# A change to a kernel

A Trainium2 kernel in raw Bass. Each change is traced through the code before it is run; then its result is given, and at the end why.

## The inputs

From the reference program:

~~~python
kernel_name = 'mk_adaln_d2_jaxref_r4_6a6db6'
~~~

The reference program's inputs, by name, type and shape:

~~~text
L0_attn_x: float32 [4, 1024, 256]
L0_attn_Wk: float32 [4, 128, 256]
L0_attn_Wq: float32 [4, 128, 256]
L0_attn_Wv: float32 [4, 128, 256]
L0_attn_W_out: float32 [256, 512]
L0_attn_b_out: float32 [256]
L0_ffn_weight: float32 [256, 256]
L0_ffn_bias: float32 [256]
L0_c: float32 [4, 256]
L0_wmod: float32 [256, 1536]
L1_attn_in_proj_w: float32 [256, 1024]
L1_attn_conv_w: float32 [512, 1, 4]
L1_attn_conv_b: float32 [512]
L1_attn_x_proj_w: float32 [512, 33]
L1_attn_dt_proj_w: float32 [1, 512]
L1_attn_dt_proj_b: float32 [512]
L1_attn_A_log: float32 [512, 16]
L1_attn_D_param: float32 [512]
L1_attn_c_proj_w: float32 [512, 256]
L1_ffn_wf: float32 [256, 256]
L1_ffn_uf: float32 [256, 256]
L1_ffn_bf: float32 [256]
L1_ffn_wi: float32 [256, 256]
L1_ffn_ui: float32 [256, 256]
L1_ffn_bi: float32 [256]
L1_ffn_wc: float32 [256, 256]
L1_ffn_uc: float32 [256, 256]
L1_ffn_bc: float32 [256]
L1_ffn_wo: float32 [256, 256]
L1_ffn_uo: float32 [256, 256]
L1_ffn_bo: float32 [256]
L1_ffn_in_c: float32 [256]
L1_c: float32 [4, 256]
L1_wmod: float32 [256, 1536]
~~~

## The kernel

This version passes the check below. Parts that the changes do not touch are left out, as marked.

~~~python
from collections import namedtuple
from contextlib import ExitStack
import concourse.bass as bass
from concourse import mybir
F32 = mybir.dt.float32
BF16 = mybir.dt.bfloat16
I32 = mybir.dt.int32
ALU = mybir.AluOpType
ACT = mybir.ActivationFunctionType
AX = mybir.AxisListType
P = 128
B, T, E = 4, 1024, 256
KE = E // P
J = T // P
# ... lines 15 to 18 left out
DI, NS = 512, 16
KD = DI // P
TAPS = 4
BLOCK = 32
HALF = 512
EPS = 1e-5
NEG = -1e30
GATES = ["f", "i", "c", "o"]
VEC = {"conv": 0, "convb": 16, "dtb": 20, "D": 24, "bf": 28, "bi": 30, "bc": 32, "c0": 34, "dtw": 36, "dtx": 40}
ROWVECS = [(0, 2), (0, 3), (0, 4), (0, 5), (1, 2), (1, 5)]
GA0, SB0, CB0, GB0, GA1, GB1 = range(6)
# ... lines 30 to 46 stand in the diff
def beside(other, main, due=0.0):
    for w in main:
        due += 0.7 if w is None else w
        while due >= 1:
            due -= 1
            next(other, None)
    for _ in other:
        pass
def build(nc, d):
    with ExitStack() as ctx:
        def sb(name, shape, dt=F32):
            return ctx.enter_context(nc.sbuf_tensor(name, shape, dt))
        names = LOADS + STORES + START + ATTENTION + MAMBA + RECURRENT + END
        S = namedtuple("S", names)(*[ctx.enter_context(nc.semaphore(n)) for n in names])
        ln = {site: LN(*[ctx.enter_context(nc.semaphore(site + "_" + n)) for n in LN._fields]) for site in SITES}
        fin_in = [ctx.enter_context(nc.semaphore(f"fin_in{i}")) for i in range(B)]
        ds = bass.ds
        pe, act, dve, pool, sp = nc.tensor, nc.scalar, nc.vector, nc.gpsimd, nc.sync
        ps = ctx.enter_context(nc.psum_tensor("ps", [P, 8, HALF], F32))
        wqT = sb("wqT", [P, HEADS, KE, DV])
        wkT = sb("wkT", [P, HEADS, KE, DV])
        wvT = sb("wvT", [P, HEADS, KE, DV])
        woT = sb("woT", [P, HEADS, E])
        ffnT = sb("ffnT", [P, KE, E])
        inw = sb("inw", [P, KE, 2 * DI])
        xpw = sb("xpw", [P, KD, 2 * NS])
        dtcol = sb("dtcol", [P, KD, P])
        cpw = sb("cpw", [P, KD, E])
        gw = {g: sb("gw" + g, [P, KE, E]) for g in GATES}
        gu = {g: sb("gu" + g, [P, KE, E]) for g in GATES}
        vecs = sb("vecs", [P, 64])
        negA = sb("negA", [P, KD, NS])
        bias_rows = sb("bias_rows", [P, 3, E])
# ... lines 80 to 86 stand in the diff
        rowmod = sb("rowmod", [P, 4, E])
        rowmod1 = sb("rowmod1", [P, 1, E])
        gbias = sb("gbias", [P, E])
        xres = sb("xres", [P, J, E])
        cT = sb("cT", [P, KE, T])
        norm = {c: (sb("stats" + c, [P, J, 6]), sb("mv" + c, [P, J, 2]), sb("veps" + c, [P, J]), sb("rstd" + c, [P, J]))
                for c in "AB"}
        amax = sb("amax", [P, J * E // BLOCK])
        qsc = sb("qsc", [P, J * E // BLOCK])
        qinv = sb("qinv", [P, J * E // BLOCK])
# ... lines 97 to 103 stand in the diff
            used[0] += n
            assert used[0] <= arena.shape[1], used[0]
            return arena[:, o:o + n]
        def v32(a):
            return a.rearrange("p (n b) -> p n b", b=BLOCK)
        def rows_view(a):
            return a.rearrange("p (j e) -> p j e", e=E)
        hA_flat = carve(KE * T)
        hA = hA_flat.rearrange("p (k t) -> p k t", k=KE)
        after_hB = 2 * T + KD * (T + TAPS - 1) + 4
        xb_flat = carve(KD * (T + TAPS - 1) + 4)
        xb_pad = xb_flat[:, :KD * (T + TAPS - 1)].rearrange("p (k t) -> p k t", k=KD)
# ... lines 116 to 132 stand in the diff
                 "c": xb_flat[:, 2 * T:4 * T].rearrange("p (k t) -> p k t", k=KE)}
        hnB, hB, tmpB = rows_view(R[2]), R[3].rearrange("p (k t) -> p k t", k=KE), rows_view(R[4])
        qT, kT = R[4][:, 0:T], R[4][:, T:2 * T]
        xin, xrow = rows_view(hA_flat), rows_view(sz_flat[:, 2 * T:4 * T])
        vs = sz_flat[:, 0:T].rearrange("p (g v) -> p g v", v=P)
        prob = sz_flat[:, T:2 * T]
        xd_flat = sz_flat[:, 0:2 * T]
# ... lines 140 to 143 left out
        modr = arena[0:B, after_hB + 24 * E:after_hB + 30 * E].rearrange("b (v e) -> b v e", e=E)
        msgn = R[1][0:B, 0:6 * E].rearrange("b (v e) -> b v e", e=E)
        wn, wqd, wscr = (xb_flat[:, 2 * E * i:2 * E * (i + 1)] for i in range(3))
        maskf = R[0][:, 0:HEADS * P].rearrange("p (h m) -> p h m", h=HEADS)
        dt_flat = dt.rearrange("p k t -> p (k t)")
        pxs = [rows_view(a) for a in (sz_flat[:, 0:2 * T], R[2], R[4])] + [pxA]
        xrs = [rows_view(a) for a in (sz_flat[:, 2 * T:4 * T], R[3], dt_flat[:, 0:2 * T])] + [xres]
        gates1 = dt_flat[:, 2 * T:2 * T + B * E].rearrange("p (b e) -> p b e", b=B)
# ... lines 152 to 160 stand in the diff
        def two(a, q):
            return a[:, 2 * q:2 * q + 2, :]
        def two_rows(bank):
            return ps[:, bank, :].rearrange("p (j e) -> p j e", j=2)
        def vec(name, i=0):
            return vecs[:, VEC[name] + i:VEC[name] + i + 1]
        units = [(half, i) for half in range(2) for i in range(B)]
        on_dve = (5, 7)
        def rows_of(t, half):
            return t[:, half * J // 2:(half + 1) * J // 2, :]
        def sp_gate1(b):
# ... lines 172 to 177 stand in the diff
            sp.dma_start(wm[:, 0, :, :], d["wmod"][:, 0, :, :]).then_inc(S.cin_in, 16)
            sp.dma_start(wm[:, 1, :, :], d["wmod"][:, 1, :, :]).then_inc(S.wmod1_in, 16)
            sp.dma_start(vecs[:, 0:44], d["vecs"]).then_inc(S.small_in, 16)
            sp.dma_start(negA[:], d["A_log"]).then_inc(S.small_in, 16)
            sp.dma_start(wn.rearrange("p (j e) -> p j e", e=E), d["ffn_w"]).then_inc(S.small_in, 16)
            sp.dma_start(xrow, d["x"][0:1, :, :].rearrange("o (p j) e -> p (o j) e", j=J)).then_inc(S.xrow_in, 16)
            sp.wait_ge(S.modrow_step, 11)
            sp.dma_start(mod_d[:, 0:4, :], modr[:, 0:4, :]).then_inc(S.mod0_out, 16)
            sp.dma_start(mod_d[:, 4:6, :], modr[:, 4:6, :]).then_inc(S.mod1_out, 16)
            sp.wait_ge(S.mod0_out, 16)
            sp.wait_ge(S.mod1_out, 16)
            sp.dma_start(rowmod[:], mod_d[0:1, 0:4, :].broadcast_to([P, 4, E])).then_inc(S.rowmod_in, 16)
            sp_gate1(0)
            for b in range(B - 1):
                if b == 0:
                    sp.wait_ge(ln["ln1"].hn, 2)
# ... lines 194 to 199 stand in the diff
                sp.dma_start(rowmod[:], mod_d[b + 1:b + 2, 0:4, :].broadcast_to([P, 4, E])).then_inc(S.rowmod_in, 16)
                sp.wait_ge(S.resA, 4 * b + 4)
                sp.dma_start(xr_d[b:b + 1, :, :].rearrange("o (p j) e -> p (o j) e", j=J), xres[:]).then_inc(S.xr_out, 16)
# ... lines 203 to 208 stand in the diff
            for i in range(B - 1):
                sp.dma_start(pxs[i], px_d[i].rearrange("(p j) e -> p j e", j=J)).then_inc(fin_in[i], 16)
                if i < B - 2:
                    sp.dma_start(xrs[i], xr_d[i].rearrange("(p j) e -> p j e", j=J)).then_inc(fin_in[i], 16)
            sp.wait_ge(S.resA, 4 * B)
            sp.dma_start(xrs[B - 2], xr_d[B - 2].rearrange("(p j) e -> p j e", j=J)).then_inc(fin_in[B - 2], 16)
            for i in range(B):
                sp.dma_start(gates1[:, i, :], mod_d[i:i + 1, GB1, :].broadcast_to([P, E])).then_inc(fin_in[i], 16)
            for n, (half, i) in enumerate(units):
                sp.wait_ge(S.fin_sum, n + 1)
                sp.dma_start(rows_of(d["out"][i].rearrange("(p j) e -> p j e", j=J), half),
                             rows_of(xrs[i], half)).then_inc(S.out, 16)
            sp.wait_ge(S.out, 16 * len(units))
        def pe_ln(site, hn, banks, b):
            L = ln[site]
# ... lines 224 to 249 left out
        def pe_rest_of_start():
# ... lines 251 to 254 left out
            for n in range(0, len(ROWVECS), 2):
                bank = 6 + n // 2 % 2
# ... lines 257 to 277 left out
        def pe_chain_b(b):
# ... lines 279 to 283 left out
            for h, dil in enumerate(DILATION):
                L = J // dil
# ... lines 286 to 332 left out
            for q in range(4):
                for j in (2 * q, 2 * q + 1):
                    hs = [h for h in range(HEADS) if j % DILATION[h] == 0]
                    for h in hs:
                        L = J // DILATION[h]
# ... lines 338 to 355 left out
            if b == 0:
                pe.wait_ge(S.ffnT, 1)
            for q in range(4):
                for j in (2 * q, 2 * q + 1):
                    for k in range(KE):
                        x = pe.matmul(ps[:, q, (j % 2) * E:(j % 2 + 1) * E], hB[:, k, j * P:(j + 1) * P],
                                      ffnT[:, k, :], start=(k == 0), stop=(k == KE - 1))
# ... lines 363 to 385 stand in the diff
            else:
                pe.wait_ge(S.px, 4 * b)
            pe.wait_ge(ln["ln3"].out, 4 * b + 4)
            for kd in range(KD):
                for c in range(2):
                    i = kd * 2 + c
                    if i >= 4:
                        pe.wait_ge(S.xc_init, 8 * b + i - 3)
                    for k in range(KE):
# ... lines 395 to 404 stand in the diff
                for c in range(2):
                    x = pe.matmul(ps[:, 4 + c, :], dtcol[:, kd, :], xc[:, kd, c * HALF:(c + 1) * HALF],
                                  start=(kd == 0), stop=(kd == KD - 1))
            x.then_inc(S.dtx_mm, 1)
            for kd in range(KD):
                for c in range(2):
                    x = pe.matmul(ps[0:2 * NS, 6 + c, :], xpw[:, kd, :], xc[:, kd, c * HALF:(c + 1) * HALF],
# ... lines 412 to 463 stand in the diff
                for j in (2 * q, 2 * q + 1):
                    for kd in range(KD):
                        x = pe.matmul(ps[:, 6 + q % 2, (j % 2) * E:(j % 2 + 1) * E], y2T[:, kd, j:T:J], cpw[:, kd, :],
                                      start=(kd == 0), stop=(kd == KD - 1))
                    if j % 2 == 0:
                        yield
                x.then_inc(S.cp_mm, 1)
# ... lines 471 to 474 left out
            for g in "fic":
                for mt_ in range(KE):
                    for c in range(2):
                        if n >= 2:
                            pe.wait_ge(S.g_ev, 12 * b + n - 1)
# ... lines 480 to 485 left out
                        x.then_inc(S.g_mm, 1)
                        n += 1
                        yield
            for q in range(4):
                if q < 2:
                    pe.wait_ge(S.g_ev, 12 * b + 11 + q)
                else:
                    pe.wait_ge(S.px, 4 * b + q - 1)
# ... lines 494 to 497 left out
                x.then_inc(S.px_mm, 1)
                yield
        def pe_program():
            first = pe_chain_b(0)
# ... lines 502 to 505 left out
            pe.wait_ge(S.cin_in, 32)
# ... lines 507 to 523 left out
        def act_ln(site, dst, banks, layer, col, b):
            L = ln[site]
# ... lines 526 to 532 left out
            for jh in range(2):
                for k in range(KE):
                    act.wait_ge(L.mm, 4 * b + n + 1)
                    out = dst[:, k, :].rearrange("e (p j) -> e j p", j=J)[:, jh * 4:(jh + 1) * 4, :]
                    act.activation(out, ps[:, banks[n % len(banks)], :].rearrange("e (j p) -> e j p", j=4), ACT.Identity,
                                   bias=mod_[:, col + k:col + k + 1],
                                   scale=mod_[:, col + 2 + k:col + 3 + k]).then_inc(L.out, 1)
# ... lines 540 to 547 left out
        def act_chain_b(b):
            yield 4
            yield from act_ln("ln1", hB, (0, 1, 2, 3), 0, 0, b)
            for h, dil in enumerate(DILATION):
                L = J // dil
# ... lines 553 to 567 left out
                act.activation(att[h], bankpair(2, n), ACT.Copy).then_inc(S.att_ev, 1)
# ... lines 569 to 575 left out
            for n in range(4):
                act.wait_ge(S.xd_mm, 4 * b + n + 1)
                act.activation(hB[:, n // 2, n % 2 * HALF:(n % 2 + 1) * HALF], ps[:, 2 + n, :], ACT.Copy).then_inc(S.xdT, 1)
# ... lines 579 to 584 left out
            if b:
                act.wait_ge(S.xr_out, 16 * b)
                act.wait_ge(ln["ln4"].out, 4 * b)
            act.activation(xres[:], xrow, ACT.Copy).then_inc(S.xres, 1)
        def act_mamba(b):
            if b == 0:
                act.wait_ge(S.ffnT, 1)
                act.wait_ge(S.mod0_out, 16)
                act.wait_ge(S.mod1_out, 16)
            else:
                act.wait_ge(S.px_out, 16 * b)
                act.wait_ge(S.c_new, b)
            for kd in range(KD):
                for c in range(2):
                    i = kd * 2 + c
                    act.wait_ge(S.xb_mm, 8 * b + i + 1)
                    act.activation(xb_pad[:, kd, TAPS - 1 + c * HALF:TAPS - 1 + (c + 1) * HALF], ps[:, 4 + i % 4, :],
# ... lines 602 to 619 stand in the diff
                act.activation(u[:, kd, :], dtx, ACT.Abs, bias=vec("dtb", kd), scale=vec("dtw", kd)).then_inc(S.dt_abs, 1)
            act.wait_ge(S.dt_abs, 4 * b + 4)
            for kd in (0, 2):
                act.activation(u[:, kd:kd + 2, :], u[:, kd:kd + 2, :], ACT.Exp, scale=-1.0).then_inc(S.sp_exp, 1)
# ... lines 624 to 662 stand in the diff
                act.wait_ge(ln["ln1"].hn, 2 * b + 4)
            yield from act_ln("ln4", hA, (6, 7), 1, 4, b)
            n = 0
            for g in "fic":
                for mt_ in range(KE):
                    for c in range(2):
                        yield
                        act.wait_ge(S.g_mm, 12 * b + n + 1)
                        act.activation(gates[g][:, mt_, c * HALF:(c + 1) * HALF], ps[:, 6 + n % 2, :],
                                       ACT.Tanh if g == "c" else ACT.Sigmoid, bias=vec("b" + g, mt_)).then_inc(S.g_ev, 1)
# ... lines 673 to 676 left out
        def act_program():
            for t, n in ((wqT, "wqT"), (wkT, "wkT"), (wvT, "wvT"), (woT, "woT")):
                act.dma_start(t[:], d[n]).then_inc(S.attn_in, 16)
            act.dma_start(bias_rows[:], d["bias_rows"].rearrange("(o a) e -> o a e", o=1).broadcast_to([P, 3, E])).then_inc(S.attn_in, 16)
            act.dma_start(inw[:], d["inw"]).then_inc(S.rest_in, 16)
            act.dma_start(xpw[:], d["xpw"]).then_inc(S.rest_in, 16)
            act.dma_start(cpw[:], d["cpw"]).then_inc(S.rest_in, 16)
            for g in GATES:
                act.dma_start(gw[g][:], d["w" + g]).then_inc(S.rest_in, 16)
                act.dma_start(gu[g][:], d["u" + g]).then_inc(S.rest_in, 16)
            first = act_chain_b(0)
            act.wait_ge(S.cin_in, 32)
            act.activation(cTin[:], cTin[:], ACT.Silu).then_inc(S.silu_c, 1)
# ... lines 690 to 702 left out
        def dve_row_stats(site, chain, src, b):
            L = ln[site]
# ... lines 705 to 716 left out
        def dve_ln(site, chain, src, hn, layer, b):
            L = ln[site]
            yield from dve_row_stats(site, chain, src, b)
            _, mv, _, rstd = norm[chain]
# ... lines 721 to 743 left out
        def dve_quantise(src, out, nblk, scr, step, at):
# ... lines 745 to 758 left out
            dve.tensor_scalar(scr, scr, 1.0, 1.5 * 2 ** 20, ALU.max, ALU.mult).then_inc(step, 1)
            yield 1.5
            dve.wait_ge(step, at + 6)
            dve.tensor_tensor(out, src, scr, ALU.add).then_inc(step, 1)
            yield 1.5
            dve.wait_ge(step, at + 7)
            dve.tensor_tensor(out, out, scr, ALU.subtract).then_inc(step, 1)
            yield 1.5
            dve.wait_ge(step, at + 8)
            dve.tensor_tensor(out, out, sc_b, ALU.mult).then_inc(step, 1)
        def dve_rest_of_start():
            dve.wait_ge(S.mask_step, 13)
            dve.wait_ge(S.ident, 1)
            dve.tensor_copy(identB[:], identF[:]).then_inc(S.masks_bf, 1)
            dve.tensor_copy(masks[:], maskf).then_inc(S.masks_bf, 1)
# ... lines 774 to 782 left out
            dve.tensor_scalar(msgn, modr, 0.0, 2.0, ALU.is_ge, ALU.mult).then_inc(S.modrow_step, 1)
            dve.wait_ge(S.modrow_step, 1)
            dve.tensor_scalar(msgn, msgn, -1.0, None, ALU.add).then_inc(S.modrow_step, 1)
            dve.wait_ge(S.modrow_step, 2)
            dve.tensor_scalar(modr[:, CB0, :], modr[:, CB0, :], 1.0, None, ALU.add).then_inc(S.modrow_step, 1)
            for v in (GA0, GB0, GA1, GB1):
                dve.tensor_tensor(modr[:, v, :], modr[:, v, :], msgn[:, v, :], ALU.mult).then_inc(S.modrow_step, 1)
            dve.wait_ge(S.modrow_step, 7)
            for v in (GA0, GB0, GA1, GB1):
                dve.scalar_tensor_tensor(modr[:, v, :], modr[:, v, :], 0.25, msgn[:, v, :], ALU.max,
                                         ALU.mult).then_inc(S.modrow_step, 1)
            dve.wait_ge(S.small_in, 48)
            yield from dve_quantise(v32(wn), v32(wqd), 2 * E // BLOCK, v32(wscr), S.wq_step, 0)
            dve.wait_ge(S.wq_mm, 1)
            dve.tensor_copy(ffnT[:].rearrange("p k e -> p (k e)"), ps[:, 6, :]).then_inc(S.ffnT, 1)
            yield
            dve.wait_ge(S.exp_A, 1)
            dve.tensor_scalar(negA[:], negA[:], -1.0, None, ALU.mult).then_inc(S.negA, 1)
            for k in range(KE):
# ... lines 802 to 807 stand in the diff
            dve.wait_ge(mul_done, n)
            dve.tensor_tensor(two(res, q), two(res, q), two(tmp, q), ALU.add).then_inc(add_done, 1)
        def dve_chain_b(b):
            yield 4
            dve.wait_ge(S.xin, 16 * (b + 1))
            yield from dve_ln("ln1", "B", xin, hnB, 0, b)
            for h, dil in enumerate(DILATION):
                L = J // dil
# ... lines 816 to 824 left out
                dve.tensor_scalar(smax[:, 0:L], smax[:, 0:L], -NORM, None, ALU.mult).then_inc(S.nmax, 1)
# ... lines 826 to 831 left out
                dve.tensor_tensor(vs[:, 0:L, :], bankpair(4, n).rearrange("p (g v) -> p g v", v=P),
                                  ssum[:, 0:L].unsqueeze(2).broadcast_to([P, L, P]), ALU.mult).then_inc(S.v_ev, 1)
# ... lines 834 to 842 left out
            _, mv, _, rstd = norm["B"]
# ... lines 844 to 873 left out
        def dve_mamba(b):
            if b == 0:
                dve.wait_ge(S.mod0_out, 16)
                dve.wait_ge(S.mod1_out, 16)
            else:
                dve.wait_ge(S.px_out, 16 * b)
            dve.memset(xb_pad[:, :, 0:TAPS - 1], 0.0).then_inc(S.pad, 1)
            dve.wait_ge(S.pad, b + 1)
            for pair in range(2):
                for tap in range(TAPS - 1):
                    for r in range(2):
                        kd = 2 * pair + r
                        dve.wait_ge(S.xc_init, 8 * b + kd * 2 + 2)
                        if tap:
                            dve.wait_ge(S.conv, 12 * b + 6 * pair + 2 * tap + r - 1)
                        dve.scalar_tensor_tensor(xc[:, kd, :], xb_pad[:, kd, tap:tap + T], vec("conv", kd * TAPS + tap),
                                                 xc[:, kd, :], ALU.mult, ALU.add).then_inc(S.conv, 1)
            dve.wait_ge(S.dtx, b + 1)
            for kd in range(KD):
# ... lines 893 to 910 stand in the diff
                dve.tensor_tensor(dt[:, kd, :], dt[:, kd, :], u[:, kd, :], ALU.add).then_inc(S.dt_add, 1)
# ... lines 912 to 956 stand in the diff
                    dve.wait_ge(S.gate1_in, 16 * (b + 1))
                    dve.wait_ge(S.xres, b + 1)
                dve.wait_ge(S.cp_mm, 4 * b + q + 1)
                dve_add_branch(rowmod1[:], xres, tmpA, q, 6 + q % 2, S.cp_tmp, S.resA, 4 * b + q + 1)
                yield
            dve.wait_ge(S.resA, 4 * b + 4)
# ... lines 963 to 965 left out
            for q in range(4):
                dve.wait_ge(S.px_mm, 4 * b + q + 1)
                dve.tensor_tensor(two(pxA, q), two_rows(6 + q % 2),
                                  bias_rows[:, 2:3, :].broadcast_to([P, 2, E]), ALU.add).then_inc(S.px, 1)
                if q == 0:
                    dve.wait_ge(S.g_ev, 12 * b + 12)
                    dve.tensor_tensor(cT[:], cT[:], gates["f"], ALU.mult).then_inc(S.c_f, 1)
                yield
            dve.wait_ge(S.c_f, b + 1)
            dve.wait_ge(S.i_g, b + 1)
            dve.tensor_tensor(cT[:], cT[:], gates["i"], ALU.add).then_inc(S.c_new, 1)
        def dve_program():
            first = dve_chain_b(0)
# ... lines 979 to 989 left out
            for n, (half, i) in enumerate(units):
# ... lines 991 to 993 left out
                dve.tensor_tensor(x, x, ps[:, 2 * half:2 * half + 2, :].rearrange("p q (j e) -> p (q j) e", j=2),
                                  ALU.add).then_inc(S.fin_add, 1)
            by_pool = by_dve = 0
            for n, (half, i) in enumerate(units):
                if n in (0, 3):
# ... lines 999 to 1001 left out
                    dve.tensor_tensor(g, g, gates1[:, units[m][1]:units[m][1] + 1, :].broadcast_to([P, J // 2, E]),
                                      ALU.mult).then_inc(S.fin_gate_dve, 1)
# ... lines 1004 to 1010 left out
                dve.tensor_tensor(y, y, x, ALU.add).then_inc(S.fin_sum, 1)
        def pool_rstd(site, chain, b):
            L = ln[site]
            _, _, veps, rstd = norm[chain]
            pool.wait_ge(L.veps, b + 1)
            pool.tensor_tensor(rstd[:], veps[:], neghalf[:], ALU.pow).then_inc(L.rstd, 1)
        def pool_bias_to_residual(gate, which, n):
            pool.tensor_tensor(gbias[:], rowmod[:, gate, :], bias_rows[:, which, :], ALU.mult).then_inc(S.gbias, 1)
            pool.wait_ge(S.gbias, n)
            pool.tensor_tensor(xrow, xrow, gbias[:].unsqueeze(1).broadcast_to([P, J, E]), ALU.add).then_inc(S.xbias, 1)
        def pool_start():
            pool.memset(identF[:], 0.0).then_inc(S.ident0, 1)
# ... lines 1023 to 1025 left out
            pool.affine_select(out=identF[:], in_=identF[:], compare_op=ALU.not_equal, fill=1.0, base=0,
                               pattern=[[-1, P]], channel_multiplier=1).then_inc(S.ident, 1)
            for step in range(3):
                pool.wait_ge(S.mask_step, 1 + 4 * step)
                for h, dil in enumerate(DILATION):
                    L = J // dil
                    mk = maskf[:, h, :].rearrange("p (b l) -> p b l", l=L)
                    pattern, base, mult = (([[-L, P // L], [-1, L]], 0, 1), ([[L, P // L], [0, L]], L - 1, -1),
# ... lines 1034 to 1046 stand in the diff
            pool_bias_to_residual(GA0, 0, 2 * b + 1)
        def pool_bias1(b):
            pool_rstd("ln2", "B", b)
            pool.wait_ge(S.n2a, b + 1)
            pool_bias_to_residual(GB0, 1, 2 * b + 2)
        def pool_i_g(b):
# ... lines 1053 to 1081 stand in the diff
            pool_bias1(0)
            pool_rstd("ln3", "B", 0)
            for b in range(B - 1):
                pool_mamba(b)
                pool_rstd("ln1", "B", b + 1)
                pool_bias0(b + 1)
                pool_rstd("ln4", "A", b)
                pool_bias1(b + 1)
                pool_rstd("ln3", "B", b + 1)
                pool_i_g(b)
            pool_mamba(B - 1)
            pool_rstd("ln4", "A", B - 1)
            pool_i_g(B - 1)
            for n, (half, i) in enumerate(units):
                if n not in on_dve:
                    x = rows_of(pxs[i], half)
                    pool.wait_ge(S.fin_tanh, n + 1)
                    pool.wait_ge(fin_in[i], 48 if i < B - 1 else 16)
                    pool.tensor_tensor(x, x, gates1[:, i:i + 1, :].broadcast_to([P, J // 2, E]),
                                       ALU.mult).then_inc(S.fin_gate_pool, 1)
# ... lines 1102 to 1106 left out
def layout(inputs):
# ... lines 1108 to 1113 left out
    def vec(v):
        return v.reshape(-1, P).T
# ... lines 1116 to 1148 left out
~~~

## The check

Each version is built for the chip and then run in the instruction-level simulator with its race detector on. The run must end, and the outputs must be finite and agree with the reference within bounds. A version can fail by a data race, a semaphore race, a deadlock, NaN or inf, wrong values, a read of memory that it has not written, or a refusal by the build. The simulator fills memory that was never written with NaN and refuses most reads of bytes that still belong to an earlier tile.

## Change 1, to the kernel above

~~~diff
--- before.py
+++ after.py
@@ -30,17 +30,16 @@
 COLVECS = [(0, 0, 1), (1, 0, 1), (1, 3, 4)]
 PACE = (0.7, 0.9, 1, 1)
 NQUANT = 9
-LOADS = ["cin_in", "wmod1_in", "small_in", "attn_in", "rest_in", "xin", "xrow_in", "rowmod_in", "gate1_in"]
-STORES = ["mod0_out", "mod1_out", "px_out", "xr_out"]
+LOADS = ["cin_in", "wmod1_in", "small_in", "attn_in", "rest_in", "xin", "xrow_in", "rowmod_in", "gate1_in", "brow_in", "crow_in"]
+STORES = ["mod0_out", "mod1_out", "px_out", "xr_out", "bc_out"]
 START = ["neghalf", "ident0", "ident", "mask_step", "silu_c", "modcol_mm", "modcol", "modT", "modrow_mm", "modrow",
-         "modrow_step", "masks_bf", "wq_step", "wq_mm", "ffnT", "exp_A", "negA", "c0", "dtcol", "pick"]
+         "modrow_step", "masks_bf", "wq_step", "wq_mm", "ffnT", "exp_A", "negA", "c0", "dtcol", "diagD"]
 ATTENTION = ["modTb0", "q_mm", "k_mm", "q_ev", "k_ev", "v_mm", "s_mm", "smax", "nmax", "e_ev", "rsum", "v_ev",
              "att_mm", "att_ev", "gbias", "xbias", "op_mm", "op_tmp", "res0", "n2a", "n2b", "q_step", "xd_mm", "xdT",
              "ffn_mm", "ffn_tmp", "res1", "modTb1", "xres"]
 MAMBA = ["pad", "xb_mm", "xb_cp", "xc_init", "conv", "z_mm", "z_ev", "xc_silu", "dtx_mm", "dtx", "bc_mm", "dt_abs",
-         "dt_lin", "dt_relu", "sp_exp", "sp_ln", "bc_step", "dt_add", "u", "b_row", "b_cp", "c_row", "dx", "y_add",
-         "decay", "inp", "scan", "prod", "gated"]
-RECURRENT = ["y2_mm", "y2T", "cp_mm", "cp_tmp", "resA", "g_mm", "g_ev", "px_mm", "px", "c_f", "i_g", "c_new"]
+         "dt_lin", "dt_relu", "sp_exp", "sp_ln", "bc_sb", "dt_add", "u", "y_add", "decay", "inp", "scan", "prod", "gated"]
+RECURRENT = ["cp_mm", "cp_tmp", "resA", "g_mm", "g_ev", "px_mm", "px", "c_f", "i_g", "c_new"]
 END = ["om", "fin_add", "fin_tanh", "fin_gate_pool", "fin_gate_dve", "fin_sum", "out"]
 LN = namedtuple("LN", "stats aggr veps rstd hn mm out")
 SITES = ("ln1", "ln2", "ln3", "ln4")
@@ -80,7 +79,7 @@
         identF = sb("identF", [P, P])
         identB = sb("identB", [P, P], BF16)
         masks = sb("masks", [P, HEADS, P], BF16)
-        pick = sb("pick", [96, 2 * NS + 1, P], BF16)
+        diagD = sb("diagD", [P, KD, P])
         neghalf = sb("neghalf", [P, J])
         modT = sb("modT", [P, 12, B])
         modTb = [sb(f"modTb{l}", [P, n]) for l, n in enumerate((4, 8))]
@@ -97,7 +96,7 @@
         smax = sb("smax", [P, 16])
         ssum = sb("ssum", [P, 16])
         cTin = sb("cTin", [P, 2, KE, B])
-        arena = sb("arena", [P, 29200])
+        arena = sb("arena", [P, 30800])
         used = [0]
         def carve(n):
             o = used[0]
@@ -116,17 +115,17 @@
         xc = carve(KD * T).rearrange("p (k t) -> p k t", k=KD)
         dt = carve(KD * T).rearrange("p (k t) -> p k t", k=KD)
         sz_flat = carve(J * DI)
-        sz = sz_flat.rearrange("p (g d) -> p g d", g=J)
+        sz = sz_flat.rearrange("p (k t) -> p k t", k=KD)
         ring = carve(10 * T)
-        abuf, even, odd, gbuf, bsb = (ring[:, 2 * i * T:2 * (i + 1) * T].rearrange("p (r t) -> p r t", r=2)
-                                      for i in range(5))
-        hbuf = (even, odd)
-        bc3 = carve(T // 2).bitcast(BF16)
+        R = [ring[:, 2 * i * T:2 * (i + 1) * T] for i in range(5)]
+        more_rows = carve(2 * T)
         u = xb_pad[:, :, 0:T]
-        R = [ring[:, 2 * i * T:2 * (i + 1) * T] for i in range(5)]
+        inp_at = [R[1 + i].rearrange("p (r t) -> p r t", r=2) for i in range(2)]
+        hc = R[3].rearrange("p (r t) -> p r t", r=2)
+        b_at = [R[0][:, 0:T], R[0][:, T:2 * T], more_rows[:, 0:T]]
+        c_at = [R[4][:, 0:T], R[4][:, T:2 * T], more_rows[:, T:2 * T]]
+        bc_sb = more_rows[0:2 * NS, T:2 * T]
         dtx = ring[:, 4 * T:5 * T]
-        mid, rem = ring[0:32, 8 * T:8 * T + T // 2].bitcast(BF16), ring[0:32, 9 * T:10 * T]
-        y2 = [a.rearrange("p (g d) -> p g d", g=J) for a in (xb_flat[:, 0:2 * T], R[0])]
         y2T = dt
         hnA, tmpA, pxA = rows_view(R[0]), rows_view(R[1]), rows_view(xb_flat[:, 0:2 * T])
         gates = {"f": xc[:, 0:2, :], "i": xc[:, 2:4, :],
@@ -152,9 +151,9 @@
         mod_d = nc.dram_tensor("mod_scratch", (B, 6, E), F32).ap()
         px_d = nc.dram_tensor("px_scratch", (B, T, E), F32).ap()
         xr_d = nc.dram_tensor("xr_scratch", (B, T, E), F32).ap()
+        bc_d = nc.dram_tensor("bc_scratch", (B, 2 * NS, T), F32).ap()
         yps = ps[:, 0:4, :].rearrange("p (r h) c -> p r (h c)", r=2)
-        cps = ps[:, 4:6, :].rearrange("p a c -> p (a c)")
-        bps = ps[:, 6:8, :].rearrange("p a c -> p (a c)")
+        hps = [ps[:, 4 + 2 * q:6 + 2 * q, :].rearrange("p a c -> p (a c)") for q in range(2)]
         bc_ps = ps[0:2 * NS, 6:8, :].rearrange("p a c -> p (a c)")
         def bankpair(q, n):
             return ps[:, q, 0:n] if n <= HALF else ps[:, q:q + 2, :].rearrange("p a c -> p (a c)")
@@ -172,6 +171,19 @@
             if b:
                 sp.wait_ge(S.resA, 4 * b)
             sp.dma_start(rowmod1[:], mod_d[b:b + 1, 4:5, :].broadcast_to([P, 1, E])).then_inc(S.gate1_in, 16)
+        def sp_rows(b):
+            sp.wait_ge(S.bc_sb, b + 1)
+            sp.dma_start(bc_d[b], bc_sb).then_inc(S.bc_out, 16)
+            sp.wait_ge(S.bc_out, 16 * (b + 1))
+            for p in range(KD // 2):
+                at = 64 * b + 32 * p
+                for s in range(NS):
+                    if at + 2 * s >= 6:
+                        sp.wait_ge(S.inp, at + 2 * s - 4)
+                    sp.dma_start(b_at[s % 3], bc_d[b, s:s + 1, :].broadcast_to([P, T])).then_inc(S.brow_in, 16)
+                    if at + 2 * s >= 6:
+                        sp.wait_ge(S.prod, at + 2 * s - 4)
+                    sp.dma_start(c_at[s % 3], bc_d[b, NS + s:NS + s + 1, :].broadcast_to([P, T])).then_inc(S.crow_in, 16)
         def sp_program():
             sp.dma_start(cTin[:], d["cT"]).then_inc(S.cin_in, 16)
             sp.dma_start(xin, d["x"][0:1, :, :].rearrange("o (j p) e -> p (o j) e", p=P)).then_inc(S.xin, 16)
@@ -194,6 +206,7 @@
                 else:
                     sp.wait_ge(S.px_mm, 4 * b)
                 sp.dma_start(xin, d["x"][b + 1:b + 2, :, :].rearrange("o (j p) e -> p (o j) e", p=P)).then_inc(S.xin, 16)
+                sp_rows(b)
                 sp.wait_ge(S.gated, 4 * b + 4)
                 sp.dma_start(xrow, d["x"][b + 1:b + 2, :, :].rearrange("o (p j) e -> p (o j) e", j=J)).then_inc(S.xrow_in, 16)
                 sp.wait_ge(S.res1, 4 * b + 4)
@@ -203,6 +216,7 @@
                 sp_gate1(b + 1)
                 sp.wait_ge(S.px, 4 * b + 4)
                 sp.dma_start(px_d[b:b + 1, :, :].rearrange("o (p j) e -> p (o j) e", j=J), pxA).then_inc(S.px_out, 16)
+            sp_rows(B - 1)
             sp.wait_ge(S.gated, 4 * B)
             sp.wait_ge(S.px_out, 16 * (B - 1))
             sp.wait_ge(S.xr_out, 16 * (B - 1))
@@ -363,23 +377,7 @@
                 x.then_inc(S.ffn_mm, 1)
                 yield
             yield from pe_ln("ln3", hnB, (0, 1, 2, 3), b)
-        def pe_broadcast_row(bank, row):
-            for c in range(2):
-                x = pe.matmul(ps[:, bank + c, :], pick[:, row, :], bc3[0:96, c * HALF:(c + 1) * HALF], start=True, stop=True)
-            return x
-        def pe_add_transposed(r, first):
-            for g in range(J):
-                x = pe.matmul(yps[:, r, g * P:(g + 1) * P], gbuf[:, r, g * P:(g + 1) * P], identF[:],
-                              start=first and g % 4 == 0, stop=False, is_transpose=True, skip_group_check=True)
-            return x
         def pe_mamba(b):
-            def z_rows(g):
-                if g >= 4:
-                    pe.wait_ge(S.z_ev, 8 * b + g - 3)
-                for k in range(KE):
-                    x = pe.matmul(ps[:, g % 4, :], hB[:, k, g * P:(g + 1) * P], inw[:, k, DI:2 * DI],
-                                  start=(k == 0), stop=(k == KE - 1))
-                x.then_inc(S.z_mm, 1)
             if b == 0:
                 pe.wait_ge(S.rest_in, 176)
                 pe.wait_ge(S.ffnT, 1)
@@ -395,10 +393,18 @@
                         x = pe.matmul(ps[:, 4 + i % 4, :], inw[:, k, kd * P:(kd + 1) * P], hB[:, k, c * HALF:(c + 1) * HALF],
                                       start=(k == 0), stop=(k == KE - 1))
                     x.then_inc(S.xb_mm, 1)
-            for g in range(8):
-                z_rows(g)
+            for kd in range(KD):
+                for c in range(2):
+                    i = kd * 2 + c
+                    if i >= 4:
+                        pe.wait_ge(S.z_ev, 8 * b + i - 3)
+                    for k in range(KE):
+                        x = pe.matmul(ps[:, i % 4, :], inw[:, k, DI + kd * P:DI + (kd + 1) * P],
+                                      hB[:, k, c * HALF:(c + 1) * HALF], start=(k == 0), stop=(k == KE - 1))
+                    x.then_inc(S.z_mm, 1)
             if b == 0:
                 pe.wait_ge(S.dtcol, 4)
+                pe.wait_ge(S.diagD, 4)
             pe.wait_ge(S.xc_silu, 4 * b + 4)
             pe.wait_ge(S.xc_init, 8 * b + 8)
             for kd in range(KD):
@@ -412,52 +418,25 @@
                                   start=(kd == 0), stop=(kd == KD - 1))
             x.then_inc(S.bc_mm, 1)
             for p in range(KD // 2):
-                at, rows, ybase = 64 * b + 32 * p, 32 * b + 16 * p, 68 * b + 34 * p
-                if p == 0:
-                    if b == 0:
-                        pe.wait_ge(S.pick, 4)
-                    pe.wait_ge(S.bc_step, 6 * b + 6)
-                    pe.wait_ge(S.dtx, b + 1)
-                else:
-                    pe.wait_ge(S.b_cp, rows)
-                pe_broadcast_row(6, 0).then_inc(S.b_row, 1)
-                pe.wait_ge(S.b_cp, rows + 1)
-                pe_broadcast_row(6, 1).then_inc(S.b_row, 1)
-                pe.wait_ge(S.dx, 4 * b + 2 * p + 1)
+                at = 64 * b + 32 * p
                 if p == 0:
                     pe.wait_ge(S.z_ev, 8 * b + 8)
                 else:
                     pe.wait_ge(S.gated, 4 * b + 2)
-                pe_add_transposed(0, True).then_inc(S.y_add, 1)
-                if p:
-                    pe.wait_ge(S.prod, at)
-                pe_broadcast_row(4, NS).then_inc(S.c_row, 1)
-                pe.wait_ge(S.dx, 4 * b + 2 * p + 2)
-                pe_add_transposed(1, True).then_inc(S.y_add, 1)
+                for r in range(2):
+                    for c in range(2):
+                        x = pe.matmul(yps[:, r, c * HALF:(c + 1) * HALF], diagD[:, 2 * p + r, :],
+                                      xc[:, 2 * p + r, c * HALF:(c + 1) * HALF], start=True, stop=False, skip_group_check=True)
+                x.then_inc(S.y_add, 1)
                 for s in range(NS):
-                    if s + 2 < NS:
-                        pe.wait_ge(S.b_cp, rows + s + 2)
-                        pe_broadcast_row(6, s + 2).then_inc(S.b_row, 1)
-                    pe.wait_ge(S.prod, at + 2 * s + 1)
-                    pe_add_transposed(0, False).then_inc(S.y_add, 1)
-                    pe.wait_ge(S.prod, at + 2 * s + 2)
-                    if s + 1 < NS:
-                        pe_broadcast_row(4, NS + s + 1).then_inc(S.c_row, 1)
-                    pe_add_transposed(1, False).then_inc(S.y_add, 1)
+                    for q in range(2):
+                        pe.wait_ge(S.prod, at + 2 * s + q + 1)
+                        for c in range(2):
+                            x = pe.matmul(yps[:, q, c * HALF:(c + 1) * HALF], identF[:], hc[:, q, c * HALF:(c + 1) * HALF],
+                                          start=False, stop=(s == NS - 1), skip_group_check=True)
+                        x.then_inc(S.y_add, 1)
         def pe_chain_a(b):
             pe.wait_ge(S.gated, 4 * b + 4)
-            n = 0
-            for kd in range(KD):
-                for c in range(2):
-                    if n >= 2:
-                        pe.wait_ge(S.y2T, 8 * b + n - 1)
-                    for g in range(4):
-                        x = pe.transpose(ps[:, 6 + n % 2, g * P:(g + 1) * P],
-                                         y2[kd // 2][:, 4 * c + g, (kd % 2) * P:(kd % 2 + 1) * P], identF[:])
-                    x.then_inc(S.y2_mm, 1)
-                    n += 1
-                    yield
-            pe.wait_ge(S.y2T, 8 * b + 8)
             for q in range(4):
                 if q >= 2:
                     pe.wait_ge(S.cp_tmp, 4 * b + q - 1)
@@ -602,18 +581,20 @@
                                    ACT.Copy).then_inc(S.xb_cp, 1)
                     act.activation(xc[:, kd, c * HALF:(c + 1) * HALF], ps[:, 4 + i % 4, :], ACT.Identity,
                                    bias=vec("convb", kd), scale=vec("conv", kd * TAPS + TAPS - 1)).then_inc(S.xc_init, 1)
-            def z_rows(g):
-                act.wait_ge(S.z_mm, 8 * b + g + 1)
-                act.activation(sz[:, g, :], ps[:, g % 4, :], ACT.Silu).then_inc(S.z_ev, 1)
-            for g in range(4):
-                z_rows(g)
+            def z_cols(i):
+                act.wait_ge(S.z_mm, 8 * b + i + 1)
+                act.activation(sz[:, i // 2, i % 2 * HALF:(i % 2 + 1) * HALF], ps[:, i % 4, :], ACT.Silu).then_inc(S.z_ev, 1)
+            for i in range(4):
+                z_cols(i)
             for kd in range(KD):
                 act.wait_ge(S.conv, 12 * b + 6 * (kd // 2) + 5 + kd % 2)
                 act.activation(xc[:, kd, :], xc[:, kd, :], ACT.Silu).then_inc(S.xc_silu, 1)
-            for g in range(4, 8):
-                z_rows(g)
+            for i in range(4, 8):
+                z_cols(i)
             act.wait_ge(S.dtx_mm, b + 1)
             act.activation(dtx, ps[:, 4:6, :].rearrange("p a c -> p (a c)"), ACT.Copy).then_inc(S.dtx, 1)
+            act.wait_ge(S.bc_mm, b + 1)
+            act.activation(bc_sb, bc_ps, ACT.Copy).then_inc(S.bc_sb, 1)
             act.wait_ge(S.dtx, b + 1)
             act.wait_ge(S.conv, 12 * b + 12)
             for kd in range(KD):
@@ -624,39 +605,19 @@
             for n, kd in enumerate((0, 2)):
                 act.wait_ge(S.sp_exp, 2 * b + n + 1)
                 act.activation(u[:, kd:kd + 2, :], u[:, kd:kd + 2, :], ACT.Ln, bias=1.0).then_inc(S.sp_ln, 1)
+            if b == 0:
+                act.wait_ge(S.negA, 1)
             for p in range(KD // 2):
-                at, rows, ybase = 64 * b + 32 * p, 32 * b + 16 * p, 68 * b + 34 * p
-                def copy_row(s):
-                    act.wait_ge(S.b_row, rows + s + 1)
-                    if at + 2 * s - 2 > 0:
-                        act.wait_ge(S.inp, at + 2 * s - 2)
-                    act.activation(bsb[:, s % 2, :], bps, ACT.Copy).then_inc(S.b_cp, 1)
-                def decay(q, s):
-                    if at + 2 * s + q - 1 > 0:
-                        act.wait_ge(S.scan, at + 2 * s + q - 1)
-                    act.activation(abuf[:, q, :], dt[:, 2 * p + q, :], ACT.Exp,
-                                   scale=negA[:, 2 * p + q, s:s + 1]).then_inc(S.decay, 1)
-                copy_row(0)
-                if b == 0 and p == 0:
-                    act.wait_ge(S.negA, 1)
-                act.wait_ge(S.dt_add, 4 * b + 2 * p + 1)
-                decay(0, 0)
-                act.wait_ge(S.dt_add, 4 * b + 2 * p + 2)
-                if p:
-                    act.wait_ge(S.y_add, ybase)
-                    for r in range(2):
-                        act.activation(gbuf[:, r, :], xc[:, 2 * p + r, :], ACT.Copy, scale=vec("D", 2 * p + r)).then_inc(S.dx, 1)
+                at = 64 * b + 32 * p
                 for s in range(NS):
-                    if s + 1 < NS:
-                        copy_row(s + 1)
-                    decay(1, s)
-                    if s + 1 < NS:
-                        decay(0, s + 1)
+                    for q in range(2):
+                        n = at + 2 * s + q + 1
+                        if n > 2:
+                            act.wait_ge(S.prod, n - 2)
+                        if s == 0:
+                            act.wait_ge(S.dt_add, 4 * b + 2 * p + q + 1)
+                        act.activation(hps[q], dt[:, 2 * p + q, :], ACT.Exp, scale=negA[:, 2 * p + q, s:s + 1]).then_inc(S.decay, 1)
         def act_chain_a(b):
-            for n in range(8):
-                act.wait_ge(S.y2_mm, 8 * b + n + 1)
-                act.activation(y2T[:, n // 2, n % 2 * HALF:(n % 2 + 1) * HALF], ps[:, 6 + n % 2, :], ACT.Copy).then_inc(S.y2T, 1)
-                yield
             for _ in range(8):
                 yield
             if b < B - 1:
@@ -802,6 +763,8 @@
                 dve.tensor_copy(cT[:, k, :], vec("c0", k).broadcast_to([P, T])).then_inc(S.c0, 1)
             yield
             for k in range(KD):
+                dve.tensor_scalar(diagD[:, k, :], identF[:], vec("D", k), None, ALU.mult).then_inc(S.diagD, 1)
+            for k in range(KD):
                 dve.tensor_copy(dtcol[:, k, :], vec("dtx", k).broadcast_to([P, P])).then_inc(S.dtcol, 1)
         def dve_add_branch(gate, res, tmp, q, bank, mul_done, add_done, n):
             dve.tensor_tensor(two(tmp, q), two_rows(bank), gate.broadcast_to([P, 2, E]), ALU.mult).then_inc(mul_done, 1)
@@ -893,18 +856,6 @@
                 dve.tensor_scalar(dt[:, kd, :], dtx, vec("dtw", kd), vec("dtb", kd), ALU.mult, ALU.add).then_inc(S.dt_lin, 1)
             dve.wait_ge(S.dt_lin, 4 * b + 4)
             dve.tensor_scalar(dt, dt, 0.0, None, ALU.max).then_inc(S.dt_relu, 1)
-            at = 6 * b
-            dve.wait_ge(S.bc_mm, b + 1)
-            dve.tensor_copy(bc3[0:32, :], bc_ps).then_inc(S.bc_step, 1)
-            dve.wait_ge(S.bc_step, at + 1)
-            dve.tensor_tensor(rem, bc_ps, bc3[0:32, :], ALU.subtract).then_inc(S.bc_step, 1)
-            dve.wait_ge(S.bc_step, at + 2)
-            dve.tensor_copy(mid, rem).then_inc(S.bc_step, 1)
-            dve.wait_ge(S.bc_step, at + 3)
-            dve.tensor_tensor(rem, rem, mid, ALU.subtract).then_inc(S.bc_step, 1)
-            dve.tensor_copy(bc3[32:64, :], mid).then_inc(S.bc_step, 1)
-            dve.wait_ge(S.bc_step, at + 4)
-            dve.tensor_copy(bc3[64:96, :], rem).then_inc(S.bc_step, 1)
             def dt_and_u(kd):
                 dve.wait_ge(S.sp_ln, 2 * b + kd // 2 + 1)
                 dve.wait_ge(S.dt_relu, b + 1)
@@ -912,45 +863,32 @@
                 dve.wait_ge(S.dt_add, 4 * b + kd + 1)
                 dve.tensor_tensor(u[:, kd, :], dt[:, kd, :], xc[:, kd, :], ALU.mult).then_inc(S.u, 1)
             def gate(pair):
-                dve.wait_ge(S.y_add, 68 * b + 34 * (pair + 1))
+                dve.wait_ge(S.y_add, 66 * b + 33 * (pair + 1))
                 dve.wait_ge(S.z_ev, 8 * b + 8)
                 for r in range(2):
                     kd = 2 * pair + r
-                    dve.tensor_tensor(y2[pair][:, :, r * P:(r + 1) * P], yps[:, r, :].rearrange("p (g d) -> p g d", d=P),
-                                      sz[:, :, kd * P:(kd + 1) * P], ALU.mult).then_inc(S.gated, 1)
+                    dve.tensor_tensor(y2T[:, kd, :], yps[:, r, :], sz[:, kd, :], ALU.mult).then_inc(S.gated, 1)
+            dve.wait_ge(S.xc_silu, 4 * b + 4)
+            dt_and_u(0)
+            dt_and_u(1)
             for p in range(KD // 2):
-                at, rows, ybase = 64 * b + 32 * p, 32 * b + 16 * p, 68 * b + 34 * p
-                def scan(q, s):
-                    n = at + 2 * s + q + 1
-                    h = hbuf[s % 2][:, q, :]
-                    dve.wait_ge(S.decay, n)
-                    dve.wait_ge(S.inp, n)
-                    dve.tensor_tensor_scan(h, abuf[:, q, :], h, 0.0, ALU.mult, ALU.add).then_inc(S.scan, 1)
-                def product(q, s):
-                    dve.wait_ge(S.scan, at + 2 * s + q + 1)
-                    dve.wait_ge(S.c_row, rows + s + 1)
-                    dve.wait_ge(S.y_add, ybase + 2 * s + q + 1)
-                    dve.tensor_tensor(gbuf[:, q, :], hbuf[s % 2][:, q, :], cps, ALU.mult).then_inc(S.prod, 1)
-                if p == 0:
-                    dve.wait_ge(S.xc_silu, 4 * b + 4)
-                    dt_and_u(0)
-                    dt_and_u(1)
-                scan(0, 0)
-                if p == 0:
-                    dt_and_u(2)
-                    dt_and_u(3)
-                else:
-                    gate(0)
+                at, rows, ybase = 64 * b + 32 * p, 32 * b + 16 * p, 66 * b + 33 * p
                 for s in range(NS):
-                    scan(1, s)
-                    product(0, s)
-                    if s + 1 < NS:
-                        scan(0, s + 1)
-                    product(1, s)
+                    for q in range(2):
+                        n = at + 2 * s + q + 1
+                        dve.wait_ge(S.decay, n)
+                        dve.wait_ge(S.inp, n)
+                        dve.tensor_tensor_scan(hps[q], hps[q], inp_at[s % 2][:, q, :], 0.0, ALU.mult, ALU.add).then_inc(S.scan, 1)
+                        if s == 0 and p == 0:
+                            dt_and_u(2 + q)
+                        if s == 0 and p and q == 0:
+                            gate(0)
+                        dve.wait_ge(S.scan, n)
+                        dve.wait_ge(S.crow_in, 16 * (rows + s + 1))
+                        dve.wait_ge(S.y_add, ybase + max(2 * s + q, 1))
+                        dve.tensor_tensor(hc[:, q, :], hps[q], c_at[s % 3], ALU.mult).then_inc(S.prod, 1)
             gate(1)
         def dve_chain_a(b):
-            for _ in range(8):
-                yield
             for q in range(4):
                 yield
                 if q == 0:
@@ -1034,13 +972,6 @@
                                            ([[-L, P // L], [0, L]], 0, 1))[step]
                     pool.affine_select(out=mk, in_=mk, compare_op=ALU.is_ge, fill=NEG, base=base,
                                        pattern=pattern, channel_multiplier=mult).then_inc(S.mask_step, 1)
-        def pool_pick():
-            pool.memset(pick[:], 0.0).then_inc(S.pick, 1)
-            for part in range(3):
-                pool.wait_ge(S.pick, part + 1)
-                pool.affine_select(out=pick[:, 0:2 * NS, :], in_=pick[:, 0:2 * NS, :], compare_op=ALU.not_equal,
-                                   fill=1.0, base=-32 * part, pattern=[[-1, 2 * NS], [0, P]],
-                                   channel_multiplier=1).then_inc(S.pick, 1)
         def pool_bias0(b):
             pool.wait_ge(S.rowmod_in, 16 * (b + 1))
             pool.wait_ge(S.xrow_in, 16 * (b + 1))
@@ -1053,29 +984,21 @@
             pool.wait_ge(S.g_ev, 12 * b + 12)
             pool.tensor_tensor(gates["i"], gates["i"], gates["c"], ALU.mult).then_inc(S.i_g, 1)
         def pool_mamba(b):
-            pool.wait_ge(S.z_mm, 8 * b + 8)
             for p in range(KD // 2):
                 at, rows = 64 * b + 32 * p, 32 * b + 16 * p
-                def inp(q, s):
-                    pool.wait_ge(S.b_cp, rows + s + 1)
-                    if at + 2 * s + q - 3 > 0:
-                        pool.wait_ge(S.prod, at + 2 * s + q - 3)
-                    pool.tensor_tensor(hbuf[s % 2][:, q, :], u[:, 2 * p + q, :], bsb[:, s % 2, :], ALU.mult).then_inc(S.inp, 1)
-                if p == 0:
-                    pool.wait_ge(S.xc_silu, 4 * b + 4)
-                    for r in range(2):
-                        pool.tensor_scalar(gbuf[:, r, :], xc[:, r, :], vec("D", r), None, ALU.mult).then_inc(S.dx, 1)
-                pool.wait_ge(S.u, 4 * b + 2 * p + 1)
-                inp(0, 0)
-                pool.wait_ge(S.u, 4 * b + 2 * p + 2)
                 for s in range(NS):
-                    inp(1, s)
-                    if s + 1 < NS:
-                        inp(0, s + 1)
+                    for q in range(2):
+                        n = at + 2 * s + q + 1
+                        if q == 0:
+                            pool.wait_ge(S.brow_in, 16 * (rows + s + 1))
+                        if s == 0:
+                            pool.wait_ge(S.u, 4 * b + 2 * p + q + 1)
+                        if n > 4:
+                            pool.wait_ge(S.scan, n - 4)
+                        pool.tensor_tensor(inp_at[s % 2][:, q, :], u[:, 2 * p + q, :], b_at[s % 3], ALU.mult).then_inc(S.inp, 1)
         def pool_program():
             pool_start()
             pool_rstd("ln1", "B", 0)
-            pool_pick()
             pool.wait_ge(S.attn_in, 80)
             pool.wait_ge(S.small_in, 48)
             pool_bias0(0)
~~~

### Trace

1. Hunks in order.
- Names: adds `brow_in`, `crow_in`, `bc_out`, `bc_sb`, `diagD`. Drops `pick`, `bc_step`, `b_row`, `b_cp`, `c_row`, `dx`, `y2_mm`, `y2T`.
- Tiles: `pick` out, `diagD` in, arena 29200 to 30800.
- Views: `sz` becomes `(k t)`. `inp_at` = R[1], R[2]; `hc` = R[3]. `b_at` = both halves of R[0] plus `more_rows[:, 0:T]`. `c_at` = both halves of R[4] plus `more_rows[:, T:2T]`, which `bc_sb` shares.
- DRAM `bc_d`; PSUM `hps` = banks 4-5 and 6-7.
- SP: new `sp_rows`.
- PE: z columns, a D matmul, an identity accumulate into `yps` (banks 0-3).
- ACT: `bc_sb` copy, decay into `hps`.
- DVE: `diagD`, in-place PSUM scan, product into `hc`, gate into `y2T`.
- Pool: input products from `b_at`; `pool_pick` gone.

2. Space. The old carves are 2048 + 4112 + 3*4096 + 10240 + 512 = 29200. The new sum is 29200 - 512 + 2048 = 30736, under 30800. In bytes per partition the arena grows 6400 and `diagD` adds 2048, while `pick` frees 33*128*2 = 8448. The net change is 0.

3. Operands. `tensor_tensor_scan(hps[q], hps[q], inp_at[...])` has one PSUM and one SBUF tensor input and writes fp32, which the PSUM rules allow on VectorE. Pool touches only `u`, `b_at` and `inp_at`, all in SBUF. Each PE matmul writes one 512-column bank.

4. Is the accumulation in `yps` sound? The D matmul has `start=True` once per bank (four matmuls, four banks), then `start=False` for 32 products. No other group opens in banks 0-3 between them. p=0 waits `z_ev` 8b+8; p=1 waits `gated` 4b+2. The `y_add` count per p is 1 + 32 = 33, matching `66 * b + 33 * (pair + 1)`.

5. Is `hc[q]` overwritten before PE reads it? The product at (s,q) waits `ybase + max(2s+q, 1)`. PE's read of (s-1,q) makes `y_add` = ybase + 1 + 2(s-1) + q + 1 = ybase + 2s + q. At s=1,q=0 that is ybase+2. At s=15,q=1 it is ybase+31. These agree. R[3] is also `hB`, last read by the z matmuls; the s=0 wait on ybase+1 is an increment by a later PE matmul, and matmuls complete in order.

6. `hps` handover. Decay n waits `prod` n-2, the previous user of the same bank pair: n=3 waits 1, n=33 waits 31, n=64 waits 62. For n=1,2 the earlier contents were drained by ACT itself (`dtx`, `bc_sb`), and `dt_add` comes after ACT's own later `sp_ln`. No bank pair is shared at once.

7. `inp_at` reuse. Pool at n waits `scan` n-4, the reader of the same slot and q (n=5 waits 1, n=33 waits 29). `dtx` lies in R[2]; Pool waits `u` 1 and 2 first, which follow every `dt_lin` and every Abs. These lines order it.

8. `bc_sb` against `c_at[2]`. The crow DMA for s=2 comes after `sp.wait_ge(S.bc_out, 16 * (b + 1))`, so the DMA reading `bc_sb` has finished. The same wait orders the reads of `bc_d[b]`.

9. Is there a cycle? SP's first guarded trip is s=3: `inp` 2, then `prod` 2, both obtainable from rows 0-2. At p=1, `gate(0)` runs before the product that waits for the D matmul, so PE's `gated` wait is met. No cycle appears.

10. Row semaphore counts. For b=0,p=0 SP issues, with no wait between them, brow 0, crow 0, brow 1, crow 1, brow 2, crow 2, since `at + 2 * s >= 6` is false for s=0,1,2. Three DMAs are then in flight on `brow_in`, each adding 16 as separate +1s. Pool's first wait is `S.brow_in, 16 * (rows + s + 1)` = 16. Can row 1's increments help reach it? The Trainium skill's page "DMA: Bandwidth & Descriptors" says that completion is not FIFO per issuing engine, and that with two DMAs in flight on one semaphore the later one's early engines can fill the count. Nothing orders row 1's issue after row 0's completion or after Pool's wait. So 16 can be, say, 12 from row 0 and 4 from row 1, and Pool would read a `b_at[0]` that has only partly landed. `crow_in` has the same shape on DVE. In the middle, brow 8 waits `inp` 12 (rows 0-5 consumed), so rows 6, 7 and 8 may be in flight together: the ambiguity persists.

11. Do the printed older loads avoid this? `small_in` is waited at 48 for three loads, `rest_in` at 176 for eleven, `attn_in` at 80 for five, and each `fin_in[i]` at its full total. `mod0_out` and `mod1_out` are separate. These printed waits take the full count of what is outstanding; the row waits take a partial one.

12. Slot reuse inside p. Brow s waits `inp` at+2s-4 = 2(s-3)+2, the last read of row s-3, the same slot while s counts on. Across p the index restarts. p=0,s=15 uses slot 15%3 = 0, and p=1,s=0 uses slot 0 again. Its guard is `inp` 32+0-4 = 28, the end of row 13. Row 15's reads are n=31 and 32. The intervening crow 15 guard is `prod` 26, which does not cover them. So the DMA of row 0 for p=1 can overwrite `b_at[0]` before Pool reads row 15, and is unordered with row 15's own DMA. `c_at[0]` has the same gap: guard `prod` 28 against readers 31 and 32.

13. p=1,s=1 goes to slot 1, last held by row 13 (n=28), and waits `inp` 30: covered. p=1,s=2 goes to slot 2, last held by row 14 (n=30), and waits 32: covered. Only s=0 is wrong. Across b, `bc_sb` follows all of DVE's convolution for b+1 and hence the whole previous row loop, so that boundary is ordered.

14. Weighing. Two faults stand. The shared-semaphore wait is met at the very first row of batch 0, on `brow_in` 16 with up to 48 outstanding. The slot overlap in `b_at[0]` and `c_at[0]` arises only at the turn from p=0 to p=1. Both come from missing orderings rather than unlucky timing. The earlier one is a wait that different increments can meet, so a semaphore race is the forecast, with the data race as the runner-up.

Verdict before the run: it fails with a semaphore race (chance of passing: 3 in 100).

### Result

The version failed with a semaphore race.

~~~text
SemaphoreRace: Pool (I-7054) waits for semaphore $109 brow_in >= 16, which can be met by SP (I-7804) (incremented it to 16) and also by SP (I-7808) (incremented it to 48): on hardware the wait may pass after either.
~~~

## Trying a fix

Step 10 found this: Pool's wait for `brow_in` >= 16 covers row 0, while SP's rows 0 to 2 take the same semaphore to 48 unguarded. `crow_in` matches. Each slot needs its own count, and a slot index continuous across `p` also closes step 12's overlap.

~~~diff
--- before.py
+++ after.py
@@ -31,5 +31,5 @@
 PACE = (0.7, 0.9, 1, 1)
 NQUANT = 9
-LOADS = ["cin_in", "wmod1_in", "small_in", "attn_in", "rest_in", "xin", "xrow_in", "rowmod_in", "gate1_in", "brow_in", "crow_in"]
+LOADS = ["cin_in", "wmod1_in", "small_in", "attn_in", "rest_in", "xin", "xrow_in", "rowmod_in", "gate1_in"]
 STORES = ["mod0_out", "mod1_out", "px_out", "xr_out", "bc_out"]
 START = ["neghalf", "ident0", "ident", "mask_step", "silu_c", "modcol_mm", "modcol", "modT", "modrow_mm", "modrow",
@@ -60,4 +60,6 @@
         ln = {site: LN(*[ctx.enter_context(nc.semaphore(site + "_" + n)) for n in LN._fields]) for site in SITES}
         fin_in = [ctx.enter_context(nc.semaphore(f"fin_in{i}")) for i in range(B)]
+        brow_in = [ctx.enter_context(nc.semaphore(f"brow_in{i}")) for i in range(3)]
+        crow_in = [ctx.enter_context(nc.semaphore(f"crow_in{i}")) for i in range(3)]
         ds = bass.ds
         pe, act, dve, pool, sp = nc.tensor, nc.scalar, nc.vector, nc.gpsimd, nc.sync
@@ -181,8 +183,9 @@
                     if at + 2 * s >= 6:
                         sp.wait_ge(S.inp, at + 2 * s - 4)
-                    sp.dma_start(b_at[s % 3], bc_d[b, s:s + 1, :].broadcast_to([P, T])).then_inc(S.brow_in, 16)
+                    g = 32 * b + 16 * p + s
+                    sp.dma_start(b_at[g % 3], bc_d[b, s:s + 1, :].broadcast_to([P, T])).then_inc(brow_in[g % 3], 16)
                     if at + 2 * s >= 6:
                         sp.wait_ge(S.prod, at + 2 * s - 4)
-                    sp.dma_start(c_at[s % 3], bc_d[b, NS + s:NS + s + 1, :].broadcast_to([P, T])).then_inc(S.crow_in, 16)
+                    sp.dma_start(c_at[g % 3], bc_d[b, NS + s:NS + s + 1, :].broadcast_to([P, T])).then_inc(crow_in[g % 3], 16)
         def sp_program():
             sp.dma_start(cTin[:], d["cT"]).then_inc(S.cin_in, 16)
@@ -885,7 +888,7 @@
                             gate(0)
                         dve.wait_ge(S.scan, n)
-                        dve.wait_ge(S.crow_in, 16 * (rows + s + 1))
+                        dve.wait_ge(crow_in[(rows + s) % 3], 16 * ((rows + s) // 3 + 1))
                         dve.wait_ge(S.y_add, ybase + max(2 * s + q, 1))
-                        dve.tensor_tensor(hc[:, q, :], hps[q], c_at[s % 3], ALU.mult).then_inc(S.prod, 1)
+                        dve.tensor_tensor(hc[:, q, :], hps[q], c_at[(rows + s) % 3], ALU.mult).then_inc(S.prod, 1)
             gate(1)
         def dve_chain_a(b):
@@ -991,10 +994,11 @@
                         n = at + 2 * s + q + 1
                         if q == 0:
-                            pool.wait_ge(S.brow_in, 16 * (rows + s + 1))
+                            pool.wait_ge(brow_in[(rows + s) % 3], 16 * ((rows + s) // 3 + 1))
                         if s == 0:
                             pool.wait_ge(S.u, 4 * b + 2 * p + q + 1)
                         if n > 4:
                             pool.wait_ge(S.scan, n - 4)
-                        pool.tensor_tensor(inp_at[s % 2][:, q, :], u[:, 2 * p + q, :], b_at[s % 3], ALU.mult).then_inc(S.inp, 1)
+                        pool.tensor_tensor(inp_at[s % 2][:, q, :], u[:, 2 * p + q, :], b_at[(rows + s) % 3],
+                                           ALU.mult).then_inc(S.inp, 1)
         def pool_program():
             pool_start()
~~~

With g = 32b+16p+s, row g reuses row g-3's slot and semaphore. The existing guards equal 2g-4 = 2(g-3)+2, so reads and waits on row g-3 precede the next load, across `p` and batches too. Four more semaphores are needed, with no more SBUF. `bc_sb` stays ordered by `bc_out` and by the convolution waits. Other hazards in the new PSUM handovers or left-out lines are the remaining risk; a pass is likely. Chance of passing: 84 in 100.

The patched version deadlocked.

~~~text
DeadlockException: Deadlock detected!
simulate(): machine quiescent with 40 timeline(s) still parked — deadlock:
  core 0 I-2905: parked on SemWait { wait: SyncWait { sync_type: semaphore, id: 161, ant_name: Some("modTb1"), wait_mode: sem_ge_imm, wait_value: Some(2), wait_reg: None }, receive_overhead_ns: 4 }
  core 0 I-4765: parked on SemWait { wait: SyncWait { sync_type: semaphore, id: 196, ant_name: Some("i_g"), wait_mode: sem_ge_imm, wait_value: Some(1), wait_reg: None }, receive_overhead_ns: 7 }
  core 0 I-4767: parked on DeviceAcquire { device: Engine { engine: DVE, component: WAIT_STAGE }, role: OTHER, parts: DeviceParts { mask: 65535, mode: 0 } }
  core 0 I-7229: parked on SemWait { wait: SyncWait { sync_type: semaphore, id: 221, ant_name: Some("ln3_veps"), wait_mode: sem_ge_imm, wait_value: Some(2), wait_reg: None }, receive_overhead_ns: 35 }
[cut]
~~~

### A second try, on top of the first

The first fault is gone; a deadlock that it hid now shows. The message, cut after four timelines, has one waiting for `i_g` >= 1 and another for `ln3_veps` >= 2. The first is the DVE's wait closing `dve_chain_a(0)`; the second is Pool's in `pool_rstd("ln3", "B", 1)`, which `pool_program` places before `pool_i_g(0)`. The DVE must therefore emit batch 1's ln3 statistics before its `i_g` wait. Change 1 deleted eight leading yields of `dve_chain_a`, and eight each of `pe_chain_a` and `act_chain_a` with the transposes and copies. `beside` consumes those yields as pacing, so it likely places that wait too early in chain b. All three queues can be given their former pacing; moving only `pool_i_g` would leave the other interleavings shifted. The parked `modTb1` >= 2 likely follows from the same cycle.

~~~diff
--- before.py
+++ after.py
@@ -441,4 +441,6 @@
         def pe_chain_a(b):
             pe.wait_ge(S.gated, 4 * b + 4)
+            for _ in range(8):
+                yield
             for q in range(4):
                 if q >= 2:
@@ -622,5 +624,5 @@
                         act.activation(hps[q], dt[:, 2 * p + q, :], ACT.Exp, scale=negA[:, 2 * p + q, s:s + 1]).then_inc(S.decay, 1)
         def act_chain_a(b):
-            for _ in range(8):
+            for _ in range(16):
                 yield
             if b < B - 1:
@@ -893,4 +895,6 @@
             gate(1)
         def dve_chain_a(b):
+            for _ in range(8):
+                yield
             for q in range(4):
                 yield
~~~

Each chain a again has as many yields before its remaining work as in the passing kernel, so `beside` emits the shared instructions in the former order on PE, ACT and DVE, and Pool's order already fits it. The transposes and copies stay removed, and no semaphore count or space total changes. The remaining risk is a hazard in batches that the deadlock kept from running, such as the reuse of `hps` or of the row slots; a pass is likely. Chance of passing: 88 in 100.

The patched version passed the check.

The pass confirms that per-slot semaphores, the continuous slot index and the restored yields together satisfy the check; it was not run on a chip. The slot index had no run of its own, nor had each queue's yields. How `beside` is called is left out, so the pacing cause was a guess that the pass supports. The patch cures both faults and keeps the new dataflow. Chain a keeps empty yields in place of the removed transposes and copies.

## Why change 1 failed

Each DMA engine posts its own +1, so a count shared by loads in flight names no single load; the Trainium skill's DMA page gives this rule. On a chip Pool could multiply by a partly landed `b_at[0]`, so harm is real there. Before the change PE broadcast the rows, with `S.b_row` rising by 1 per row in PE's own order.

The second fault rests on another rule: a queue issues in program order, so a wait holds back everything placed behind it, including what another queue needs before it can satisfy that wait. Before the change the eight leading yields of `dve_chain_a` likely kept its closing wait on `S.i_g` behind the ln3 work of the next batch, which cannot be read off directly because the calls of `beside` are left out; `pool_program` asks for that order, since `pool_rstd("ln3", "B", b + 1)` stands before `pool_i_g(b)`. Removing work together with its yields moved instructions that the diff itself leaves alone.

The trace in hindsight. Step 10 decided the first result, and the message confirms the wait and the total that it names.

Step 12's slot overlap stands on the code, but no run reported it: the first run stopped at the semaphore. The patched version lacks it, since row 16 now takes slot 1, last read by row 13 at `inp` 28, exactly its guard 2*16-4.

Step 9 concluded "No cycle appears" after looking only at the row loop, and step 14's count of two faults misses the deadlock for the same reason. Step 1 lists the hunks without the yields removed from the three chain-a generators. The deadlock of the first try lay there, and its forecast missed it too, naming only data hazards and left-out lines as the remaining risk.

To carry over. When on-chip broadcasts are replaced by a ring of prefetch DMAs, count how many loads can be in flight on each semaphore at each partial wait. Where there can be more than one, give each slot its own semaphore, or otherwise order the later load's issue after the wait or after the earlier load's completion. Where the row count (16) is no multiple of the slots (3), check the reuse guard at the turn where the index restarts. Where generators are interleaved by their yields, treat a removed yield as a reordering of the queue, and compare each wait's new place with the order of the queue that signals it.
